# A change to a kernel

A Trainium2 kernel in raw Bass. Each change is traced through the code before it is run; then its result is given, and at the end why.

## The inputs

The reference program's inputs, by name, type and shape:

~~~text
L0_attn_x: float32 [2, 2048, 512]
L0_attn_norm_scale: float32 [512]
L0_attn_in_proj_w: float32 [512, 2312]
L0_attn_conv_weight: float32 [4, 1024]
L0_attn_conv_bias: float32 [1024]
L0_attn_A_log: float32 [8]
L0_attn_dt_bias: float32 [8]
L0_attn_D: float32 [1024]
L0_attn_out_proj_w: float32 [1024, 512]
L0_ffn_router_w: float32 [64, 512]
L0_ffn_router_bias: float32 [64]
L0_ffn_gate_w: float32 [64, 128, 512]
L0_ffn_up_w: float32 [64, 128, 512]
L0_ffn_down_w: float32 [64, 512, 128]
L0_ffn_sh_gate_w: float32 [2, 512, 512]
L0_ffn_sh_up_w: float32 [2, 512, 512]
L0_ffn_sh_down_w: float32 [2, 512, 512]
~~~

## The kernel

This version passes the check below. Parts that the changes do not touch are left out, as marked.

~~~python
from contextlib import ExitStack
import concourse.bass as bass
from concourse import mybir
ALU = mybir.AluOpType
ACT = mybir.ActivationFunctionType
F32 = mybir.dt.float32
F32R = mybir.dt.float32r
BF16 = mybir.dt.bfloat16
U32 = mybir.dt.uint32
AX_X = mybir.AxisListType.X
P = 128
BATCH, SEQ, D = 2, 2048, 512
T = BATCH * SEQ
KD = D // P
E, K, F, CAP = 64, 4, 128, 64
SLOTS = E * CAP
ROW = D + 2 * K + 1
# ... lines 18 to 24 left out
TR = BR // P
BS = 256
NS = T // BS
TS = BS // P
# ... lines 29 to 35 left out
EU = 3
# ... lines 37 to 46 left out
DI, NH, DS, CONV = 1024, 8, 128, 4
HP = DI // NH
CI = DI // P
BM = 256
NM = T // BM
TM = BM // P
XM = 3
LO_AT = 32
CR = LO_AT + NH
PROJ = 2 * DI + NH + 2 * DS
SPLIT_COL = NH + 6 * P
# ... lines 58 to 62 left out
def is_(n, value):
    return isinstance(n, int) and n == value
def wait(engine, sem, value):
    if not is_(value, 0):
        engine.wait_ge(sem, value)
def wait_apart(c, ne, *waits):
    waits = [(sem, value if isinstance(value, int) else ne.to_reg(value)) for sem, value in waits if not is_(value, 0)]
# ... lines 70 to 74 left out
class Region:
    def __init__(self, nc, tag, first):
        self.nc, self.tag, self.next = nc, tag, first
    def __call__(self, name, shape, dt=F32, like=None, past=0):
# ... lines 79 to 83 left out
        at = self.next
        self.next += (size + 31) // 32 * 32
        return self.nc.alloc_sbuf_tensor_at(f"{self.tag}_{name}", shape, dt, offset=at)
# ... lines 87 to 98 left out
def make_constants(nc, c, pool):
    built = c.built
    g = nc.gpsimd
    g.memset(c.ones[:], 1.0).then_inc(built, 1)
    g.memset(c.ident[:], 0.0).then_inc(built, 1)
# ... lines 104 to 107 left out
    g.memset(c.picks[:], 0.0).then_inc(built, 1)
# ... lines 109 to 111 left out
    g.affine_select(out=c.ident[:], in_=c.ident[:], compare_op=ALU.not_equal, fill=1.0, base=0,
                    pattern=[[-1, P]], channel_multiplier=1).then_inc(built, 1)
    g.affine_select(out=c.upto[:], in_=c.ones[:], compare_op=ALU.is_ge, fill=0.0, base=0,
                    pattern=[[1, P]], channel_multiplier=-1).then_inc(built, 1)
    g.affine_select(out=c.before[:], in_=c.ones[:], compare_op=ALU.is_ge, fill=0.0, base=-1,
# ... lines 117 to 119 left out
    g.affine_select(out=c.picks[:], in_=c.picks[:], compare_op=ALU.not_equal, fill=1.0, base=0,
# ... lines 121 to 124 left out
    g.affine_select(out=c.picks[:], in_=c.picks[:], compare_op=ALU.not_equal, fill=1.0, base=-LO_AT,
# ... lines 126 to 132 left out
    g.tensor_copy(c.ones_bf[:], c.ones[:]).then_inc(built, 1)
# ... lines 134 to 136 left out
def ffn(nc, tag, c, sems, src, acc, xg, turned, shw, routw, routb, ew, first_token, clear_slots, merge_all, prior=None):
# ... lines 138 to 146 left out
    with ExitStack() as ctx:
# ... lines 148 to 154 left out
        sb = Region(nc, tag, c.first_byte)
        w_hi, w_lo = sb("w_hi", [P, SHW], F32R), sb("w_lo", [P, SHW], F32R)
        w_at, gap = c.first_byte, LINE - 64
        sb = Region(nc, tag, c.first_byte + SHARED_AT)
        hts_hi, hts_lo = [None, None], [None, None]
        hts_hi[0], hts_lo[0] = sb("hts_hi0", [P, KD, BS], F32R, w_at, gap), sb("hts_lo0", [P, KD, BS], F32R, w_at, gap)
        sb = Region(nc, tag, c.first_byte + HS_AT)
# ... lines 162 to 188 left out
        rows = [ex(f"rows{u}", [P, ROW]) for u in range(EU)]
# ... lines 190 to 237 left out
        norms = lambda at: at // TS + 1 if at < TR else at // TR + 2
# ... lines 239 to 271 left out
        def sync(sp):
# ... lines 273 to 277 left out
            def load_pair(q):
# ... lines 279 to 287 left out
                sp.dma_start(rows[u][:], xg_q[q]).then_inc(rows_loaded[u], 16)
# ... lines 289 to 313 left out
            def load_router():
                sp.dma_start(r_raw, routw.rearrange("p (k e) -> p k e", k=KD)).then_inc(small_loaded, 16)
                sp.dma_start(rbias[:], routb.to_broadcast([P, E])).then_inc(small_loaded, 16)
# ... lines 317 to 379 left out
        def gpsimd(pool):
            g_ = nc.gpsimd
            def inv_std(r):
                for at, n in [(0, TS), (TS, TS)] if r == 0 else [(r * TR, TR)]:
                    pool.wait_ge(var_ready, norms(at))
                    g_.tensor_tensor(rstd[:, at:at + n], var_eps[:, at:at + n], c.neg_half[:, 0:n],
                                     ALU.pow).then_inc(rstd_ready, 1)
            def send_rows(r, first, count):
                if first == 0:
                    wait_apart(c, g_, (slots_cleared, 16 if clear_slots else 0), (slot_ready, r + 1))
                for at in range(first, first + count):
                    j = at // K
                    g_.indirect_dma_start(
                        out=xg, out_offset=bass.IndirectOffsetOnAxis(ap=slot_now[r % HR][:, at:at + 1], axis=0),
                        in_=hr[r % HR][:, j, :], in_offset=None, bounds_check=SLOTS - 1,
                        oob_is_err=False).then_inc(rows_sent[r % HR], 16)
            def clear_acc(i):
                first = (NR + 1) * BS
                n = (2 * HALF - first) // (CLEARS * P)
                at = first + i * n * P
                pool.dma_start(acc[at:at + n * P, :].rearrange("(p a) d -> p a d", p=P),
                               zeros[:, 0:D].unsqueeze(1).to_broadcast([P, n, D])).then_inc(acc_cleared, 16)
# ... lines 402 to 412 left out
            def merge(first, rows, done):
                pool.dma_start(acc[first:first + rows, :], acc[HALF + first:HALF + first + rows, :], accum_op=ALU.add,
# ... lines 415 to 417 left out
            def program():
# ... lines 419 to 422 left out
                if clear_slots:
                    n = SLOTS // P
                    pool.wait_ge(w_lo_done, PIECES)
                    pool.dma_start(xg.rearrange("(p a) d -> p (a d)", p=P).rearrange("p (n m) -> p n m", n=n),
                                   zeros[:, :].unsqueeze(1).to_broadcast([P, n, ROW])).then_inc(slots_cleared, 16)
# ... lines 428 to 482 left out
        def scalar(act):
            a = nc.scalar
            def split(o):
# ... lines 486 to 489 left out
                a.activation(w_hi[:, i * PIECE:(i + 1) * PIECE], stage[slot_of[o]], ACT.Copy).then_inc(w_hi_done, 1)
            def normed(b):
# ... lines 492 to 499 left out
                for j in range(TS):
                    at = b * TS + j
                    a.activation(hs[:, j, :], rows_of[:, j, :], ACT.Identity,
                                 bias=neg_mean[:, at:at + 1]).then_inc(hs_mid, 1)
                for j in range(TS):
                    at = b * TS + j
                    act.wait_ge(hs_mid, own(b) * TS - TS + j + 1)
                    a.activation(hs[:, j, :], hs[:, j, :], ACT.Identity,
                                 scale=rstd[:, at:at + 1]).then_inc(hs_ready, 1)
            def turned_s(b, half):
                act.wait_ge(ts_full, 2 * own(b) - 1 + half)
                a.activation(hts_hi[b % 2][:, 2 * half:2 * half + 2, :], turned_in(b, half)[:, :, :], ACT.Copy).then_inc(hts_hi_ready, 1)
# ... lines 512 to 516 left out
            def product_hi(i):
# ... lines 518 to 520 left out
                a.activation(act_hi[:, i % 2, :, :], prod[:, i % 2, :, :], ACT.Copy).then_inc(act_hi_ready, 1)
            def turned_r(r, k):
# ... lines 523 to 528 left out
                a.activation(htr_hi[:, k % 2, :], p_x0[:], ACT.Copy).then_inc(htr_hi_ready, 1)
            def turn_logits(r):
# ... lines 531 to 534 left out
                a.activation(logit_t[:], p_x1[:], ACT.Copy).then_inc(logit_t_ready, 1)
# ... lines 536 to 538 left out
            def rows_out(q):
                act.wait_ge(xt_full, q + 1)
                a.activation(xt[:, q % 2, :, :], p_x0[:, :].rearrange("p (k t) -> p k t", k=KD), ACT.Copy).then_inc(xt_ready, 1)
# ... lines 542 to 546 left out
            def expert_out(q):
# ... lines 548 to 550 left out
                a.activation(y[q % EY][:], p_x2[:], ACT.Copy).then_inc(y_ready, 1)
# ... lines 552 to 571 left out
            def program():
# ... lines 573 to 581 left out
                a.activation(r_both[:, :, 0, :], r_view, ACT.Copy).then_inc(r_split, 1)
# ... lines 583 to 617 left out
        def tensor(pe):
# ... lines 619 to 623 left out
            def turn_s(b, half):
# ... lines 625 to 627 left out
                for kk in range(2):
                    k = 2 * half + kk
                    for j in range(TS):
                        mm = t.matmul(turned_in(b, half)[:, kk, j * P:(j + 1) * P], hs[:, j, k * P:(k + 1) * P], c.ident[:],
# ... lines 632 to 667 left out
            def turn_r(r, k):
# ... lines 669 to 671 left out
                for j in range(TR):
                    mm = t.matmul(p_x0[:, j * P:(j + 1) * P], hr[r % HR][:, j, k * P:(k + 1) * P], c.ident[:],
# ... lines 674 to 701 left out
            def turn_rows(q):
                pe.wait_ge(rows_loaded[q % EU], 16 * (q // EU + 1))
                wait(pe, xt_ready, q)
                for k in range(KD):
                    mm = t.matmul(p_x0[:, k * P:(k + 1) * P], rows[q % EU][:, k * P:(k + 1) * P], c.ident[:],
# ... lines 707 to 718 left out
            def turn_prod(q):
                pe.wait_ge(eprod_ready, q + 1)
                wait(pe, pt_ready, q)
                t.matmul(p_x1[:, 2 * F:2 * F + P], eprod[:, q % 2, :], c.ident[:],
# ... lines 723 to 795 left out
        def vector(dve):
# ... lines 797 to 826 left out
            def norm_apply(r):
# ... lines 828 to 830 left out
                for j in range(TR):
                    at = r * TR + j
                    v.tensor_scalar(hr[u][:, j, 0:D], xr[:, j, :], mv[:, at, 0:1], rstd[:, at:at + 1],
# ... lines 834 to 839 left out
            def choose_best(r):
# ... lines 841 to 845 left out
                v.tensor_tensor(biased[:], p_logit, rbias[:].unsqueeze(1).to_broadcast([P, TR, E]), ALU.add)
                link(v.tensor_reduce(top_logit[:], p_logit, AX_X, ALU.max))
                v.tensor_tensor(expo[:], p_logit, top_logit[:].unsqueeze(2).to_broadcast([P, TR, E]),
# ... lines 849 to 856 left out
            def mark_chosen(r):
                link(v.tensor_tensor(
                    onehot[:].rearrange("p j k e -> p (j k) e"),
                    c.expert_no[:].unsqueeze(1).to_broadcast([P, TR * K, E]),
                    choice[:].rearrange("p j k -> p (j k)").unsqueeze(2).to_broadcast([P, TR * K, E]),
                    ALU.is_equal))
                with nc.allow_low_precision(reason="a sum of zeros and at most one 1"):
                    v.tensor_reduce(chosen[:], onehot[:].rearrange("p j k e -> p j e k"), AX_X,
                                    ALU.add).then_inc(chosen_ready, 1)
            def assign_slots(r):
# ... lines 867 to 871 left out
                link(v.tensor_tensor(picked[:], onehot[:], place[:].unsqueeze(2).to_broadcast([P, TR, K, E]), ALU.mult))
# ... lines 873 to 877 left out
            def assign_weights(r):
                u = r % HR
                dve.wait_ge(expo_ready, r + 1)
                link(v.tensor_tensor(picked[:], onehot[:], expo[:].unsqueeze(2).to_broadcast([P, TR, K, E]), ALU.mult))
# ... lines 882 to 884 left out
                v.tensor_tensor(hr[u][:, :, R_WEIGHT:R_WEIGHT + K], weight[:],
                                wsum[:].unsqueeze(2).to_broadcast([P, TR, K]), ALU.mult).then_inc(slot_ready, 1)
# ... lines 887 to 909 left out
            def know(q):
                u = q % EU
                token = rows[u][:, R_TOKEN:R_TOKEN + 1]
# ... lines 913 to 915 left out
                link(v.scalar_tensor_tensor(hit[:], rows[u][:, R_SLOT:R_SLOT + K], c.slot_no[:, q:q + 1],
                                            rows[u][:, R_WEIGHT:R_WEIGHT + K], ALU.is_equal, ALU.mult))
# ... lines 918 to 1014 left out
        f.sp, f.pool, f.act, f.pe, f.dve = (
            sync(nc.sync), gpsimd(nc.gpsimd), scalar(nc.scalar), tensor(nc.tensor), vector(nc.vector))
        f.up_full, f.down_done, f.acc_ready, f.added, f.ts_full, f.act_hi_ready, f.y_full = (
            up_full, down_done, acc_ready, added, ts_full, act_hi_ready, y_full)
        f.TURNED = 2 * own(NS - 1)
        f.BEFORE_LAST_ADDED, f.ALL_ADDED = block_added[NS - 2], ALL_ADDED
        return f
def mamba(nc, c, s, src, dst, ins, prior):
    src_b = src[0:T, :].rearrange("(b j p) d -> b p j d", p=P, j=TM)
    odd_b = src[HALF:HALF + T, :].rearrange("(b j p) d -> b p j d", p=P, j=TM)
    dst_b = dst.rearrange("(b j p) d -> b p j d", p=P, j=TM)
    DT0, B0, C0, SSM0, GATE0 = 0, NH, NH + DS, NH + 2 * DS, NH + 2 * DS + DI
    OUTC = 1024
    IN_PIECES, OUT_PIECES = len(IN_WIDTHS), CI * D // OUTC
    N_PIECES = IN_PIECES + OUT_PIECES
    B_PIECES = (PROJ - SPLIT_COL) // (2 * P)
    STAGES = 4
    SLOT_OF = [0, 1, 2, 3, 0, 1, 2, 3, 2, 0, 1, 0, 1, 0]
    UPFRONT = IN_PIECES - 1
    SSM_PIECE, GATE_PIECE = 2, 2 + CI // 2
    HALO = CONV - 1
    CLEARED = len([name for name in prior.sems if name not in OWN])
    JOBS = 5 + 2 * CI
    J_DT, J_C, J_B, J_TOK, J_CUM = 0, 1, 2, 3, 6
    J_SSM = [4, 5, 7, 8, 9, 10, 11, 12]
    J_GATE = list(range(13, 21))
    IN_X, IN_Y = [J_GATE[2], J_GATE[3]], [None, J_GATE[4]]
    RING = [job for job in range(JOBS) if job not in IN_X + IN_Y]
    with ExitStack() as ctx:
        def ps(name, shape, dt=F32):
            return ctx.enter_context(nc.psum_tensor(f"m_{name}", shape, dt))
        def sem(name):
            return s(f"m_{name}")
        sb = Region(nc, "m", c.first_byte + ROUTED_AT)
        w_at, gap = c.first_byte, LINE - 64
        wi_a = (sb("wi_a_hi", [P, KD, SPLIT_COL - NH], F32R, w_at), sb("wi_a_lo", [P, KD, SPLIT_COL - NH], F32R, w_at))
        w_dt = sb("w_dt", [P, KD, CR], F32R)
        h, bt = sb("h", [P, TM, D]), sb("bt", [P, BM])
        ht_hi, ht_lo = sb("ht_hi", [P, KD, BM], F32R, w_at, gap), sb("ht_lo", [P, KD, BM], F32R, w_at, gap)
        sb.next += (w_at - sb.next) % LINE
        both, x = Region(nc, "m", sb.next), [None] * XM
        stage = [sb("stage0", [P, KD * 2 * P]), sb("stage1", [P, KD * 2 * P])]
        y_hi, y_lo = [both("y_hi0", [P, CI, P], F32R)], [both("y_lo0", [P, CI, P], F32R)]
        nscale, convw, convb, dskip = sb("nscale", [P, KD]), sb("convw", [P, CI, CONV]), sb("convb", [P, CI]), sb("dskip", [P, CI])
        dtb, a_neg = sb("dtb", [P, NH]), sb("a_neg", [P, NH])
# ... lines 1060 to 1066 stand in the diff
        dtraw = tok[:, TM * P:]
        dtv, nabs, dt, la = sb("dtv", [P, TM, NH]), sb("nabs", [P, TM, NH]), sb("dt", [P, TM, NH]), sb("la", [P, TM, NH])
# ... lines 1069 to 1078 stand in the diff
        wi_b_hi = sb("wi_b_hi", [P, B_PIECES, KD, 2 * P], F32R)
        wo_hi = sb("wo_hi", [P, CI, D], F32R)
        both = Region(nc, "m", sb.next)
        gate = sb("gate", [P, CI, BM])
        y_hi.append(both("y_hi1", [P, CI, P], F32R))
        y_lo.append(both("y_lo1", [P, CI, P], F32R))
        wi_b = wi_b_hi, sb("wi_b_lo", [P, B_PIECES, KD, 2 * P], F32R)
        wo_lo = sb("wo_lo", [P, CI, D], F32R)
        xt = sb("xt", [P, CI, BM])
        sb = Region(nc, "m", c.first_byte + SHARED_AT)
        both = Region(nc, "m", sb.next)
        ssm = sb("ssm", [P, CI, HALO + BM])
        stage += [both("stage2", [P, KD * 2 * P]), both("stage3", [P, KD * 2 * P])]
        sb = Region(nc, "m", c.first_byte + HS_AT)
        x[2], x[1] = sb("x2", [P, TM, D]), sb("x1", [P, TM, D])
        cdec_both = sb("cdec", [P, TM, NH, P])
        decay_both = sb("decay", [P, TM, NH, P])
        cdec, decay = [cdec_both[:, j, :, :] for j in range(TM)], [decay_both[:, j, :, :] for j in range(TM)]
        xdt_both = sb("xdt", [P, TM, NH, HP])
        xdt = [xdt_both[:, j, :, :] for j in range(TM)]
        xs, state = sb("xs", [P, NH, HP]), sb("state", [P, NH, HP])
        def wi(first, n):
            if first == DT0:
                return w_dt[:, :, 0:NH], w_dt[:, :, LO_AT:CR]
            if first < SPLIT_COL:
                return [part[:, :, first - NH:first - NH + n] for part in wi_a]
            i, at = divmod(first - SPLIT_COL, 2 * P)
            return [part[:, i, :, at:at + n] for part in wi_b]
        p_x, p_y, p_cr, p_ab = (ps(name, [P, 2, 512]) for name in ("p_x", "p_y", "p_cr", "p_ab"))
        def ab_of(job):
            for bank, jobs in ((p_x, IN_X), (p_y, IN_Y)):
                if job in jobs:
                    return bank[:, jobs.index(job), :]
            return p_ab[:, RING.index(job) % 2, :]
        heads = lambda t: t[:, :, :].rearrange("p b (h q) -> p (b h) q", q=P)
        wide = lambda t: t[:, :, :].rearrange("p b (h q) -> p (b h) q", q=BM)
        HH = NH // 2
        flat = lambda t: t[:, :, :].rearrange("p a b -> p (a b)")
        piece_loaded = [sem(f"piece_loaded{i}") for i in range(STAGES)]
        small_loaded, w_hi_done, w_lo_done = sem("small_loaded"), sem("w_hi_done"), sem("w_lo_done")
        a_exp, set_up, gap_set = sem("a_exp"), sem("set_up"), sem("gap_set")
        x_loaded, x_stored = [sem(f"x_loaded{u}") for u in range(XM)], [sem(f"x_stored{u}") for u in range(XM)]
        x_added, odd_loaded = [sem(f"x_added{u}") for u in range(XM)], sem("odd_loaded")
        var_ready, inv_ready, h_ready = sem("var_ready"), sem("inv_ready"), sem("h_ready")
        t_full, ht_hi_ready, ht_ready = sem("t_full"), sem("ht_hi_ready"), sem("ht_ready")
# ... lines 1124 to 1126 left out
        pick_ready, cum_t_ready, cum_hi_ready, cum_lo_ready = (
            sem("pick_ready"), sem("cum_t_ready"), sem("cum_hi_ready"), sem("cum_lo_ready"))
# ... lines 1129 to 1139 left out
        def piece(i):
            at = stage[SLOT_OF[i]]
            if i < IN_PIECES:
                first, n = sum(IN_WIDTHS[:i]), IN_WIDTHS[i]
                hi, lo = wi(first, n)
                return ins["winp"][:, KD * first:KD * (first + n)], KD * n, [
                    (at[:, k * n:(k + 1) * n], hi[:, k, :], lo[:, k, :], nscale[:, k:k + 1]) for k in range(KD)]
            cols = slice((i - IN_PIECES) * OUTC, (i - IN_PIECES + 1) * OUTC)
            return ins["wout"][:, cols], OUTC, [(at[:, 0:OUTC], flat(wo_hi)[:, cols], flat(wo_lo)[:, cols], None)]
# ... lines 1149 to 1151 left out
        def sync(sp):
# ... lines 1153 to 1159 left out
            def early():
# ... lines 1161 to 1164 left out
                sp.dma_start(dtb[:], ins["dtb"].to_broadcast([P, NH])).then_inc(small_loaded, 16)
                sp.dma_start(a_neg[:], ins["alog"].to_broadcast([P, NH])).then_inc(small_loaded, 16)
# ... lines 1167 to 1193 left out
        def gpsimd(pool):
# ... lines 1195 to 1211 left out
            def block_(n):
                def decay_state(j):
                    pool.wait_ge(etot_ready, n * TM + j + 1)
                    pool.wait_ge(state_ready, n * TM + j + 1)
                    g.tensor_tensor(state_dec[:], state[:], etot[:, j, :].unsqueeze(2).to_broadcast([P, NH, HP]),
                                    ALU.mult).then_inc(state_dec_ready, 1)
                def decay_inputs(j):
# ... lines 1219 to 1221 left out
                    g.tensor_tensor(xs[:], xdt[j][:], to_end[:, j, :].unsqueeze(2).to_broadcast([P, NH, HP]),
                                    ALU.mult).then_inc(xs_ready, 1)
                decay_state(0)
                for i in range(2):
                    pool.wait_ge(cdec_exp, n * 2 + i + 1)
                    part = cdec_both[:, :, i * HH:(i + 1) * HH, :]
                    g.tensor_tensor(part, part, ct[:, :].rearrange("p (j t) -> p j t", j=TM).unsqueeze(2).to_broadcast(
                        [P, TM, HH, P]), ALU.mult).then_inc(cdec_ready, 1)
                if n + 2 < NM:
                    add_odd(n + 2)
                if not is_(n, NM - 1):
                    inv_std(n + 1)
                else:
                    phase.follow.pool.early()
                decay_inputs(0)
                if not is_(n, NM - 1):
                    decay_inputs(1)
                    decay_state(1)
            def first():
                pool.wait_ge(x_loaded[0], 16)
                pool.wait_ge(odd_loaded, 16)
            def early():
                inv_std(0)
            def program():
                add_odd(1)
                for n in range(NM):
                    if n == 4:
                        clear_prior()
                    block_(n)
            part = Names()
            part.first, part.early, part.program = first, early, program
            return part
        def scalar(act):
            a = nc.scalar
            def split(i):
                act.wait_ge(piece_loaded[SLOT_OF[i]], 16 * uses(i))
                for at, hi, _, scale in piece(i)[2]:
                    ins_ = a.activation(hi, at, ACT.Identity if scale is not None else ACT.Copy,
                                        **({"scale": scale} if scale is not None else {}))
                ins_.then_inc(w_hi_done, 1)
            def turned(n):
                for r in range(2):
                    act.wait_ge(t_full, n * 2 + r + 1)
                    a.activation(ht_hi[:, 2 * r:2 * r + 2, :], p_cr[:, r, :].rearrange("p (k t) -> p k t", k=2),
                                 ACT.Copy).then_inc(ht_hi_ready, 1)
            def copy_job(n, job, out, rows=P):
                act.wait_ge(ab_full, n * JOBS + job + 1)
                cols = out.free_size()
                part = ab_of(job)[0:rows, 0:cols]
                a.activation(out, part if len(out.shape) == 2 else part.rearrange("p (j q) -> p j q", j=out.shape[1]),
# ... lines 1272 to 1278 stand in the diff
            def tokens_out(n):
                wait(act, s_full, n * TM)
                copy_job(n, J_TOK, tok[:, :])
            def softplus(n):
                act.wait_ge(nabs_ready, n + 1)
                a.activation(nabs[:], nabs[:], ACT.Exp).then_inc(soft_exp, 1)
                act.wait_ge(soft_exp, n + 1)
                a.activation(nabs[:], nabs[:], ACT.Ln, bias=c.ones[:, 0:1]).then_inc(soft_ready, 1)
            def block_(n):
                def ssm_job(m):
                    act.wait_ge(ab_full, n * JOBS + J_SSM[m] + 1)
                    if m == 0:
                        act.wait_ge(halo_ready, n + 1)
                        wait(act, y_ready, n * TM)
                    a.activation(xt[:, m, :], ab_of(J_SSM[m])[:, 0:BM], ACT.Identity,
                                 bias=convb[:, m:m + 1], scale=convw[:, m, HALO:CONV]).then_inc(tap_ready, 1)
                    a.activation(ssm[:, m, HALO:], ab_of(J_SSM[m])[:, 0:BM], ACT.Copy).then_inc(ab_free, 1)
                    if is_(n, 0) and UPFRONT + m < N_PIECES:
                        split(UPFRONT + m)
                ssm_job(0)
                ssm_job(1)
                wait(act, diff_ready, n * (TM * NH))
                act.wait_ge(ab_full, n * JOBS + J_CUM + 1)
                wait(act, cum_lo_ready, n)
                a.activation(cum_t[:], ab_of(J_CUM)[0:NH, BM:2 * BM], ACT.Copy).then_inc(cum_t_ready, 1)
                copy_job(n, J_CUM, cum[:, :, :, :].rearrange("p a j h -> p (a j h)"))
                act.wait_ge(cum_t_ready, n + 1)
                wait(act, cr_full, n * TM)
                a.activation(cum_rows[0:NH, :], cum_t[:], ACT.Copy).then_inc(cum_hi_ready, 1)
                wait_apart(c, a, (ab_free, n * JOBS + J_CUM + 1), (state_dec_ready, n * TM))
                a.activation(etot[:, 0, :], cum[:, 1, 0, :], ACT.Exp, bias=c.cut[:, n:n + 1]).then_inc(etot_ready, 1)
                a.activation(etot[:, 1, :], cum[:, 1, 1, :], ACT.Exp).then_inc(etot_ready, 1)
                act.wait_ge(to_end_ready, n + 1)
                a.activation(to_end[:], to_end[:], ACT.Exp).then_inc(ends_ready, 1)
                ssm_job(2)
                def carried(i):
                    wait_apart(c, a, (cr_full, n * 2 + i + 1), (y_full, n * TM))
                    for j in range(TM):
                        bias = {"bias": c.cut[:, n:n + 1]} if j == 0 else {}
                        ins_ = a.activation(cdec[j][:, i * HH:(i + 1) * HH, :], wide(p_cr)[:, :, j * P:(j + 1) * P],
                                            ACT.Exp, **bias)
                    ins_.then_inc(cdec_exp, 1)
                def within(i):
                    act.wait_ge(diff_ready, (n * 2 + i) * NH + NH)
# ... lines 1323 to 1328 left out
                def gate_job(m):
                    if m == 0:
                        wait(act, out_full, n * TM)
                    copy_job(n, J_GATE[m], gate[:, m, :])
# ... lines 1333 to 1346 left out
                silu_half(1)
                for m in range(6, CI):
                    gate_job(m)
                if is_(n, NM - 1):
                    act.wait_ge(cleared, CLEARED)
                    phase.follow.act.early(0)
                act.wait_ge(ab_free, n * JOBS + J_GATE[7] + 1)
                a.activation(gate[:], gate[:], ACT.Silu).then_inc(gate_ready, 1)
                if not is_(n, NM - 1):
                    turned(n + 1)
                    head(n + 1)
                else:
                    phase.follow.act.early(1)
                for j in range(TM):
                    more = j == 1 and n + 1 < NM
                    if more:
                        tokens_out(n + 1)
                    act.wait_ge(y_gated, n * TM + j + 1)
                    if j == 0 and n > 0:
                        act.wait_ge(out_full, n * TM - 1)
                    a.activation(y_hi[j][:], xt[:, :, j * P:(j + 1) * P], ACT.Copy).then_inc(y_hi_ready, 1)
                    if more:
                        softplus(n + 1)
                if is_(n, NM - 1):
                    phase.follow.act.early(2)
            def early(u):
                if u == 0:
                    act.wait_ge(small_loaded, 96)
                    a.activation(a_neg[:], a_neg[:], ACT.Exp).then_inc(a_exp, 1)
                    a.activation(w_dt[:, :, NH:LO_AT], c.ones[:, 0:LO_AT - NH].unsqueeze(1).to_broadcast([P, KD, LO_AT - NH]),
                                 ACT.Copy, scale=0.0).then_inc(gap_set, 1)
                    split(0)
                    split(1)
                    split(2)
                if u == 1:
                    split(3)
                    freed(0)
                    split(4)
                    split(5)
                if u == 2:
                    freed(1)
                    split(6)
                    split(7)
                if u == 3:
# ... lines 1391 to 1399 stand in the diff
                head(0)
                tokens_out(0)
                softplus(0)
                act.wait_ge(prior.down_done, NS * UN)
                act.wait_ge(prior.added, prior.BEFORE_LAST_ADDED)
                for n in range(NM):
                    block_(n)
            part = Names()
            part.early, part.program = early, program
            return part
        def tensor(pe):
            t = nc.tensor
            def three(out, l_hi, l_lo, r_hi_, r_lo_, first, last):
                t.matmul(out, l_hi, r_hi_, start=first, stop=False)
                t.matmul(out, l_hi, r_lo_, start=False, stop=False)
                return t.matmul(out, l_lo, r_hi_, start=False, stop=last)
            def turn(n):
                pe.wait_ge(h_ready, n * TM + TM)
                wait(pe, diff_ready, n * (TM * NH))
                for k in range(KD):
                    for j in range(TM):
                        mm = t.matmul(p_cr[:, k // 2, (k % 2) * BM + j * P:(k % 2) * BM + (j + 1) * P],
                                      h[:, j, k * P:(k + 1) * P], c.ident[:], is_transpose=True,
                                      start=True, stop=True)
                    if k % 2:
                        mm.then_inc(t_full, 1)
            def ab(n, job):
                if job in IN_X:
                    wait(pe, out_ready, n * TM)
                elif job in IN_Y:
                    wait(pe, y_read, n * TM)
                else:
                    at = RING.index(job)
                    before = n * JOBS + RING[at - 2] - (JOBS if at < 2 else 0)
                    if before >= 0:
                        pe.wait_ge(ab_free, before + 1)
                return ab_of(job)
            def project_dt(n):
                if is_(n, 0):
                    pe.wait_ge(w_lo_done, 1)
                    pe.wait_ge(gap_set, 1)
                out = ab(n, J_DT)[0:CR, 0:BM]
                for k in range(KD):
                    for part in (ht_hi, ht_lo):
                        mm = t.matmul(out, w_dt[:, k, :], part[:, k, :], start=(k == 0 and part is ht_hi),
                                      stop=(k == KD - 1 and part is ht_lo))
                mm.then_inc(ab_full, 1)
            def project(n, job, col):
                if is_(n, 0):
                    pe.wait_ge(w_lo_done, (col - NH) // (2 * P) + 2)
                out = ab(n, job)[:, 0:BM]
                hi, lo = wi(col, P)
                for k in range(KD):
                    mm = three(out, hi[:, k, :], lo[:, k, :],
                               ht_hi[:, k, :], ht_lo[:, k, :], k == 0, k == KD - 1)
                mm.then_inc(ab_full, 1)
            def to_tokens(n):
                pe.wait_ge(ab_free, n * JOBS + J_B + 1)
# ... lines 1458 to 1464 stand in the diff
                mm.then_inc(ab_full, 1)
            def cumulate(n):
                pe.wait_ge(la_ready, n + 1)
                out = ab(n, J_CUM)
                for i, m in enumerate((c.upto, c.ones)):
# ... lines 1470 to 1476 stand in the diff
                    pe.wait_ge(prior.acc_ready, NS * TS)
                wait(pe, y_read, n * TM)
                for j in range(TM):
                    tokens = slice(j * P, (j + 1) * P)
                    mm = t.matmul(p_y[:, 0, tokens], bt[:, tokens], ct[:, tokens], start=True, stop=True)
                mm.then_inc(cb_full, 1)
            def spread(n, i):
                if i == 0:
                    pe.wait_ge(state_ready, n * TM + 1)
                    pe.wait_ge(pick_ready, 1)
                    pe.wait_ge(cum_lo_ready, n + 1)
                else:
# ... lines 1489 to 1495 stand in the diff
                pe.wait_ge(xt_ready, n * 2 + 2)
                if j == 0:
                    wait(pe, out_ready, n * TM)
                    pe.wait_ge(ab_free, n * JOBS + J_GATE[3] + 1)
                else:
                    pe.wait_ge(xdt_half, n + 1)
                for m in range(CI):
                    if j == 1 and m == CI // 2:
                        pe.wait_ge(xdt_ready, n * TM + 1)
                    mm = t.matmul(heads(p_x)[:, m, :], xt[:, m, j * P:(j + 1) * P], c.ident[:],
                                  is_transpose=True, start=True, stop=True)
                mm.then_inc(xtr_full, 1)
            def y_product(n, j):
                pe.wait_ge(xdt_ready, n * TM + j + 1)
                pe.wait_ge(decay_ready, n * TM + j + 1)
                pe.wait_ge(cdec_ready, n * 2 + 2)
                pe.wait_ge(state_ready, n * TM + j + 1)
                if j == 0:
                    pe.wait_ge(ab_free, n * JOBS + J_GATE[4] + 1)
                    pe.wait_ge(cb_ready, n + 1)
                wait(pe, y_read, n * TM + j)
                for hd in range(NH):
                    out = heads(p_y)[:, hd, :]
                    t.matmul(out, xdt[j][:, hd, :], decay[j][:, hd, :], start=True, stop=False)
                    mm = t.matmul(out, state[:, hd, :], cdec[j][:, hd, :], start=False, stop=True)
                mm.then_inc(y_full, 1)
            def state_product(n, j):
                pe.wait_ge(xs_ready, n * TM + j + 1)
                if is_(n, NM - 1) and j == 0:
                    pe.wait_ge(diff_ready, (n * TM + TM) * NH)
                elif j == 0:
                    pe.wait_ge(ht_ready, (n + 1) * 2 + 2)
                else:
                    pe.wait_ge(state_ready, n * TM + j + 1)
                for b in range(2):
                    mm = t.matmul(p_cr[:, b, :], btok[:, j, :],
                                  xs[:, :, :].rearrange("p h q -> p (h q)")[:, b * 512:(b + 1) * 512],
                                  start=True, stop=True)
                mm.then_inc(s_full, 1)
            def out_product(n, j):
                pe.wait_ge(y_ready, n * TM + j + 1)
                if is_(n, 0):
                    pe.wait_ge(w_lo_done, N_PIECES)
                if j == 0:
                    pe.wait_ge(xdt_ready, n * TM + TM)
# ... lines 1541 to 1549 left out
            def block_(n):
# ... lines 1551 to 1556 left out
                if not is_(n, 0):
# ... lines 1558 to 1568 left out
                if not is_(n, NM - 1):
# ... lines 1570 to 1573 left out
                if not is_(n, NM - 1):
# ... lines 1575 to 1596 left out
        def vector(dve):
# ... lines 1598 to 1603 left out
            def split(i):
                dve.wait_ge(w_hi_done, i + 1)
                for at, hi, lo, scale in piece(i)[2]:
                    if scale is not None:
                        ins_ = v.scalar_tensor_tensor(lo, at, scale, hi.bitcast(F32), ALU.mult, ALU.subtract)
                    else:
                        ins_ = v.tensor_tensor(lo, at, hi.bitcast(F32), ALU.subtract)
                ins_.then_inc(w_lo_done, 1)
            def norm_stats(n):
# ... lines 1613 to 1619 left out
                for j in range(TM):
                    ins_ = v.bn_stats(stats[:, j, :], x[u][:, j, :])
                link(ins_)
                for j in range(TM):
                    ins_ = v.bn_aggr(mv[:, j, :], stats[:, j, :])
                link(ins_)
# ... lines 1626 to 1637 left out
            def norm_rest(n):
                u = n % XM
                dve.wait_ge(h_ready, n * TM + TM)
                for j in range(TM):
                    ins_ = v.tensor_scalar(x[u][:, j, :], x[u][:, j, :], one_inv[:, j:j + 1], mean_inv[:, j:j + 1],
                                           ALU.mult, ALU.subtract)
                link(ins_)
            def turned(n):
                for r in range(2):
                    dve.wait_ge(ht_hi_ready, n * 2 + r + 1)
                    v.tensor_tensor(ht_lo[:, 2 * r:2 * r + 2, :], p_cr[:, r, :].rearrange("p (k t) -> p k t", k=2),
                                    ht_hi[:, 2 * r:2 * r + 2, :].bitcast(F32), ALU.subtract).then_inc(ht_ready, 1)
            def time_steps(n):
                dve.wait_ge(ab_free, n * JOBS + J_TOK + 1)
                link(v.tensor_tensor(dtv[:], dtraw.rearrange("p (j h) -> p j h", j=TM),
                                     dtb[:].unsqueeze(1).to_broadcast([P, TM, NH]), ALU.add))
                v.scalar_tensor_tensor(nabs[:], dtv[:], -1.0, dtv[:], ALU.mult, ALU.min).then_inc(nabs_ready, 1)
            def decay_steps(n):
                dve.wait_ge(soft_ready, n + 1)
                dve.wait_ge(cr_full, n * TM)
                link(v.scalar_tensor_tensor(dt[:], dtv[:], 0.0, nabs[:], ALU.max, ALU.add))
                v.tensor_tensor(la[:], dt[:], a_neg[:].unsqueeze(1).to_broadcast([P, TM, NH]),
# ... lines 1660 to 1664 left out
            def cum_lo(n):
                dve.wait_ge(cum_hi_ready, n + 1)
                v.tensor_tensor(cum_rows[LO_AT:CR, :], cum_t[:], cum_rows[0:NH, :].bitcast(F32),
                                ALU.subtract).then_inc(cum_lo_ready, 1)
            def mask_cb(n):
                dve.wait_ge(cb_full, n + 1)
                v.tensor_tensor(cb[:], p_y[:, 0, 0:TM * P].rearrange("p (j t) -> p j t", j=TM),
                                c.upto[:].unsqueeze(1).to_broadcast([P, TM, P]), ALU.mult).then_inc(cb_ready, 1)
            def differences(n, i):
                dve.wait_ge(cdec_exp, n * 2 + i + 1)
                dve.wait_ge(y_full, n * TM)
                for at in range(HH):
                    hd = i * HH + at
                    for j in range(TM):
                        v.tensor_scalar(decay[j][:, hd, :], wide(p_cr)[:, at, j * P:(j + 1) * P], cum[:, 0, j, hd:hd + 1],
                                        0.0, ALU.subtract, ALU.min).then_inc(diff_ready, 1)
            def by_cb(n, j):
                dve.wait_ge(cb_ready, n + 1)
                dve.wait_ge(decay_exp, n * 2 + 2)
                v.tensor_tensor(decay[j][:], decay[j][:], cb[:, j, :].unsqueeze(1).to_broadcast([P, NH, P]),
                                ALU.mult).then_inc(decay_ready, 1)
            def convolve(n, m):
                dve.wait_ge(ab_free, n * JOBS + J_SSM[m] + 1)
                for i in range(HALO):
                    ins_ = v.scalar_tensor_tensor(xt[:, m, :], ssm[:, m, i:i + BM], convw[:, m, i:i + 1],
                                                  xt[:, m, :], ALU.mult, ALU.add)
                    if i < HALO - 1:
                        link(ins_)
                ins_.then_inc(conv_ready, 1)
                if is_(n, 0) and UPFRONT + m < N_PIECES:
                    split(UPFRONT + m)
            def times_dt(n, j):
                dve.wait_ge(xtr_full, n * TM + j + 1)
                if is_(n, 0):
# ... lines 1699 to 1702 left out
                for part in parts:
                    ins_ = v.tensor_tensor(xdt[j][:, part, :], heads(p_x)[:, part, :],
                                           dt[:, j, part].unsqueeze(2).to_broadcast([P, NH // len(parts), HP]), ALU.mult)
                    if j == 0 and part.start == 0:
                        ins_.then_inc(xdt_half, 1)
                ins_.then_inc(xdt_ready, 1)
            def skip_part(n, j):
                tokens = slice(j * P, (j + 1) * P)
                dve.wait_ge(y_full, n * TM + j + 1)
                for m in range(CI):
                    ins_ = v.scalar_tensor_tensor(xt[:, m, tokens], xt[:, m, tokens], dskip[:, m:m + 1],
                                                  heads(p_y)[:, m, :], ALU.mult, ALU.add)
                ins_.then_inc(y_read, 1)
# ... lines 1716 to 1724 left out
            def add_state(n, j):
                dve.wait_ge(s_full, n * TM + j + 1)
                dve.wait_ge(state_dec_ready, n * TM + j + 1)
                v.tensor_tensor(state[:], state_dec[:], heads(p_cr), ALU.add).then_inc(state_ready, 1)
# ... lines 1729 to 1752 left out
            def program():
# ... lines 1754 to 1760 left out
                for n in range(NM):
# ... lines 1762 to 1785 left out
                    by_cb(n, 1)
                    if more:
                        dve.wait_ge(conv_ready, n * CI + CI)
                        v.tensor_scalar(ssm[:, :, 0:HALO], ssm[:, :, BM:BM + HALO], c.keep[:, n + 1:n + 2], None,
                                        ALU.mult).then_inc(halo_ready, 1)
                        norm_apply(n + 1)
                    times_dt(n, 0)
                    if more:
                        turned(n + 1)
                    times_dt(n, 1)
                    if more:
                        norm_rest(n + 1)
                    skip_part(n, 0)
                    if more:
                        add_state(n, 0)
                        gated(n, 0)
                    else:
                        add_state(n, 0)
                        phase.follow.dve.early(1)
                        gated(n, 0)
                    halves(n, 0)
                    skip_part(n, 1)
                    gated(n, 1)
                    if more:
                        time_steps(n + 1)
                        add_state(n, 1)
                    halves(n, 1)
                    if more:
                        decay_steps(n + 1)
                    else:
                        phase.follow.dve.early(2)
                add_out(NM - 1, 0)
                add_out(NM - 1, 1)
            part = Names()
            part.early, part.program = early, program
            return part
        phase.sp, phase.pool, phase.act, phase.pe, phase.dve = (
            sync(nc.sync), gpsimd(nc.gpsimd), scalar(nc.scalar), tensor(nc.tensor), vector(nc.vector))
        phase.ab_full, phase.ab_free, phase.y_full, phase.y_read, phase.out_full, phase.out_ready, phase.x_stored = (
            ab_full, ab_free, y_full, y_read, out_full, out_ready, x_stored)
        phase.JOBS, phase.EARLY_USED = JOBS, (NM - 1) * JOBS + J_SSM[3] + 1
        phase.LAST_STORED = 16 * len(range((NM - 1) % XM, NM, XM))
        return phase
def build(nc, ins, out):
    with ExitStack() as ctx:
        def sb(name, shape, dt=F32):
            return ctx.enter_context(nc.sbuf_tensor(name, shape, dt))
        c = Names()
        c.ones, c.ident, c.upto = sb("ones", [P, P]), sb("ident", [P, P]), sb("upto", [P, P])
        c.before, c.ones_bf = sb("before", [P, P], BF16), sb("ones_bf", [P, P], BF16)
        c.expert_no, c.neg_half = sb("expert_no", [P, E]), sb("neg_half", [P, 8])
        c.keep, c.cut = sb("keep", [P, NM + 1]), sb("cut", [P, NM])
        c.fold, c.token_no = sb("fold", [P, E]), sb("token_no", [P, TILES])
        c.slot_no, c.spare_row = sb("slot_no", [P, PAIRS]), sb("spare_row", [P, 1])
        c.picks = sb("picks", [P, NH])
        c.first_byte = (nc.sbuf_base + 31) // 32 * 32
        after_ffn = nc.dram_tensor("after_ffn", (2 * HALF, D), F32).ap()
        after_mamba = nc.dram_tensor("after_mamba", (T, D), F32).ap()
        turned = nc.dram_tensor("turned_rows", (NS, P, 2, KD * BS), F32).ap()
        xg = nc.dram_tensor("slot_rows", (SLOTS, ROW), F32).ap()
        weights = (ins["shw"], ins["routw"], ins["routb"], ins["ew"])
        s = lambda name: ctx.enter_context(nc.semaphore(name))
        c.built, c.BUILT = s("constants_built"), 21
        with Phase(nc) as s:
            first = ffn(nc, "a", c, s, ins["x"], after_ffn, xg, turned, *weights, 0, True, False)
            state_space = first.follow = mamba(nc, c, s, after_ffn, after_mamba, ins, first)
            own = {name: s(f"{name}_b") for name in OWN}
            second = state_space.follow = ffn(nc, "b", c, lambda name: own.get(name, first.sems[name]), after_mamba, out,
                                              xg, turned, *weights, T, False, True, state_space)
            parts = first, state_space, second
            with nc.Block() as block:
                @block.sync
                def _(sp):
                    for part in parts:
                        part.sp.program()
                @block.gpsimd
                def _(pool):
                    make_constants(nc, c, pool)
                    for part in parts:
                        part.pool.program()
                @block.scalar
                def _(act):
                    for part in parts:
                        part.act.program()
                @block.tensor
                def _(pe):
                    for part in parts:
                        part.pe.program()
                @block.vector
                def _(dve):
                    for part in parts:
                        part.dve.program()
def layouts(np, inputs):
    g = {k: np.asarray(v) for k, v in inputs.items()}
    def by_slice(w, n):
        return w.reshape(n, P, -1).transpose(1, 0, 2).reshape(P, -1)
    gate = g["L0_ffn_sh_gate_w"].reshape(FS, D).T
# ... lines 1883 to 1922 left out
~~~

## The check

Each version is built for the chip and then run in the instruction-level simulator with its race detector on. The run must end, and the outputs must be finite and agree with the reference within bounds. A version can fail by a data race, a semaphore race, a deadlock, NaN or inf, wrong values, a read of memory that it has not written, or a refusal by the build. The simulator fills memory that was never written with NaN and refuses most reads of bytes that still belong to an earlier tile.

## Change 1, to the kernel above

~~~diff
--- before.py
+++ after.py
@@ -1060,7 +1060,7 @@
         assert sb.next <= prior.pairs_end
         x[0], ct = sb("x0", [P, TM, D]), sb("ct", [P, BM])
         early = sb.next
-        dtt = sb("dtt", [CR, BM])
+        dtt = sb("dtt", [P, BM])
         cum_t = Region(nc, "m", early)("cum_t", [NH, BM])
         tok = sb("tok", [P, TM * P + TM * NH])
         btok = tok[:, 0:TM * P].rearrange("p (j n) -> p j n", j=TM)
@@ -1069,10 +1069,10 @@
         stats, mv = sb("stats", [P, TM, 6]), sb("mv", [P, TM, 2])
         var2, inv2 = sb("var2", [P, 2, TM]), sb("inv2", [P, 2, TM])
         one_inv, mean_inv = sb("one_inv", [P, TM]), sb("mean_inv", [P, TM])
-        cum_rows = sb("cum_rows", [CR, BM], F32R)
+        cum_rows = sb("cum_rows", [P, BM], F32R)
         cb = sb("cb", [P, TM, P])
         cum = sb("cum", [P, 2, TM, NH])
-        pick = sb("pick", [CR, NH], F32R)
+        pick = sb("pick", [P, NH], F32R)
         to_end, etot = sb("to_end", [P, TM, NH]), sb("etot", [P, TM, NH])
         state_dec = sb("state_dec", [P, NH, HP])
         sb = Region(nc, "m", c.first_byte)
@@ -1272,7 +1272,7 @@
                              ACT.Copy).then_inc(ab_free, 1)
             def head(n):
                 wait(act, cum_lo_ready, n)
-                copy_job(n, J_DT, dtt[:, :], CR)
+                copy_job(n, J_DT, dtt[0:CR, :], CR)
                 wait(act, cdec_ready, n * TM)
                 copy_job(n, J_C, ct[:, :])
                 copy_job(n, J_B, bt[:, :])
@@ -1391,9 +1391,10 @@
                     turned(0)
                     freed(2)
                     split(8)
-                    a.activation(cum_rows[:].rearrange("p (j t) -> p j t", j=TM),
-                                 c.ones[0:CR, :].unsqueeze(1).to_broadcast([CR, TM, P]), ACT.Copy, scale=0.0)
-                    a.activation(pick[:], c.picks[0:CR, :], ACT.Copy).then_inc(pick_ready, 1)
+                    for rows in (cum_rows, dtt):
+                        a.activation(rows[:].rearrange("p (j t) -> p j t", j=TM),
+                                     c.ones[:, :].unsqueeze(1).to_broadcast([P, TM, P]), ACT.Copy, scale=0.0)
+                    a.activation(pick[:], c.picks[:], ACT.Copy).then_inc(pick_ready, 1)
             def freed(u):
                 act.wait_ge(prior.up_full, (NS - 1) * UN + u + 1)
             def program():
@@ -1458,7 +1459,7 @@
                 out = ab(n, J_TOK)
                 for j in range(TM):
                     at = TM * P + j * NH
-                    t.matmul(out[:, at:at + NH], dtt[:, j * P:(j + 1) * P], c.picks[0:CR, :], start=True, stop=True)
+                    t.matmul(out[:, at:at + NH], dtt[:, j * P:(j + 1) * P], c.picks[:], start=True, stop=True)
                 for j in range(TM):
                     mm = t.matmul(out[:, j * P:(j + 1) * P], bt[:, j * P:(j + 1) * P], c.ident[:],
                                   is_transpose=True, start=True, stop=True)
@@ -1470,7 +1471,8 @@
                     t.matmul(out[:, i * TM * NH:(i + 1) * TM * NH], m[:],
                              la[:, :, :].rearrange("p j h -> p (j h)"), start=True, stop=True)
                 for j in range(TM):
-                    mm = t.matmul(out[0:NH, BM + j * P:BM + (j + 1) * P], la[:, j, :], c.upto[:], start=True, stop=True)
+                    mm = t.matmul(out[:, BM + j * P:BM + (j + 1) * P], la[:, j, :].unsqueeze(1).to_broadcast([P, P // NH, NH]),
+                                  c.upto[:], start=True, stop=True)
                 mm.then_inc(ab_full, 1)
             def b_by_c(n):
                 if n == 0:
@@ -1489,7 +1491,7 @@
                     pe.wait_ge(diff_ready, (n * 2 + i) * NH)
                 for at in range(HH):
                     hd = i * HH + at
-                    mm = t.matmul(wide(p_cr)[:, at, :], pick[:, hd:hd + 1].to_broadcast([CR, P]),
+                    mm = t.matmul(wide(p_cr)[:, at, :], pick[:, hd:hd + 1].to_broadcast([P, P]),
                                   cum_rows[:, :], start=True, stop=True)
                 mm.then_inc(cr_full, 1)
             def x_to_tokens(n, j):
~~~

### Trace

**1. Hunks in order.**
- Allocation 1: `dtt` goes from `[CR, BM]` to `[P, BM]`, that is 40 to 128 partitions. `cum_t` still aliases its first byte.
- Allocation 2: `cum_rows` and `pick` go from CR to P partitions.
- `head`: the `J_DT` copy now targets `dtt[0:CR, :]`.
- `early(3)`: a loop zeroes all of `cum_rows` and `dtt`. `pick` is copied from all of `c.picks`.
- `to_tokens`: the contraction covers 128 rows of `dtt` and `c.picks`.
- `cumulate`: the stationary operand is `la[:, j, :]` repeated 16 times. The output is all 128 partitions of columns BM onward.
- `spread`: the contraction covers 128 rows of `pick` and `cum_rows`.

**2. Space.** The free sizes per partition are unchanged: 256·4 = 1024 bytes for `dtt` and for `cum_rows`, and 8·4 = 32 bytes for `pick`. `Region` advances by `(size + 31) // 32 * 32`; how `size` is formed is left out. A partition count should not enter it, since each `sb(...)` call takes a byte range for all partitions. Later offsets therefore stay put.

**3. Do other tiles use partitions 40 to 127 of these bytes?** Each `sb(...)` call takes a fresh byte range for all partitions. The one printed alias is `Region(nc, "m", early)("cum_t", [NH, BM])`, on partitions 0 to 7 of `dtt`. No other printed mamba tile is placed on these ranges.

**4. Contents of `dtt` over time.** In `early(3)`, ScalarE writes 0·1 = 0 to all 128 rows. `head(0)` writes rows 0 to 39 from PSUM. Rows 8 to 31 of that result are zero because `w_dt[:, :, NH:LO_AT]` is set with `scale=0.0`. Rows 40 to 127 keep zero.

In block 0, `cum_t` overwrites rows 0 to 7. `head(1)` restores rows 0 to 39 before `to_tokens(1)`. The same holds at n=7 and n=15. Neither writer touches rows 40 and up, so a single zeroing is enough for the 16 blocks.

**5. Can `cum_t` overwrite rows the wider matmul still reads?** The `cum_t` copy waits `ab_full >= n*JOBS + J_CUM + 1`, which is 7 at n=0. The `J_TOK` matmuls count as job 3. PE matmuls complete in program order, so the reads of `dtt` are over by then. For the next block, `head(n)` waits `cum_lo_ready >= n`, which covers VectorE's read of `cum_t`.

**6. Is the zeroing visible to PE in `to_tokens(0)`?** PE runs `pe.wait_ge(ab_free, n * JOBS + J_B + 1)`, here 3. ScalarE raises `ab_free` on the `J_DT`, `J_C` and `J_B` copies, all issued after the zeroing. The Trainium skill's PSUM page gives ScalarE a strict FIFO queue, and semaphore updates attached to engine instructions fire on completion. The third increment therefore follows the zeroing. The code before the change relies on the same kind of order for `cum_rows`: only the following `pick` copy increments `pick_ready`. This read is covered.

**7. The two ScalarE writes of `dtt` rows 0 to 39.** Nothing printed makes `head(0)` wait for the zeroing's own completion: `copy_job` waits for `ab_full`, and PE's `project_dt(0)` needs `w_lo_done` and `gap_set`, which come from earlier work. The pair is write after write on one strict FIFO engine, with the `pick` copy between the two. The copy reads PSUM and not `dtt`, so no stale value can be consumed. The stream order keeps the later data on top. A detector that wanted a semaphore for such a pair would be a remaining risk.

**8. Does the early write hit live bytes of the first phase?** Previously `dtt` was first written in `head(0)`; now the write comes in `early(3)`. That call follows `freed(2)`, which waits `prior.up_full >= (NS - 1) * UN + 3`. `cum_rows`, placed later in the same region, was already zeroed at this spot. `turned(0)` in the same call needs `h` made from `x[0]`, which sits just below `ct` and `dtt`, so the bytes around `dtt` are in mamba's hands by then. The first phase's allocations at these exact bytes are left out. The printed lines show no live reader.

**9. `pick` and `c.picks`.** `g.memset(c.picks[:], 0.0)` covers all partitions. The two visible selects place ones on the diagonal with base 0 and base `-LO_AT`, over all of `c.picks[:]`. With NH = 8 columns the ones would fall on rows 0 to 7 and 32 to 39, and the rest stays zero; part of the pattern lines is left out. With this, rows 40 to 127 add 0·0, finite and zero, provided the moving rows are finite.

**10. `cum_rows` in `spread`.** Rows 8 to 31 and 40 to 127 are zero from `early(3)`. Rows 0 to 7 come from ScalarE and rows 32 to 39 from `cum_lo`. PE waits `pick_ready >= 1` and `cum_lo_ready >= n + 1`, and `pick_ready` comes after both zero writes. The stationary `pick[:, hd:hd+1].to_broadcast([P, P])` is 128 by 128, matching 128 output partitions. Sums are unchanged: hi plus lo of row `hd`.

**11. `cumulate` shapes.** `la[:, j, :]` is `[128, 8]`; after `unsqueeze(1)` and the broadcast it is `[128, 16, 8]`, 128 stationary columns with steps 0 and 1. The output is `[128, 128]`. For j=0 it covers columns 256 to 383, and for j=1 columns 384 to 511, one 2 KiB bank. Output row r holds head r mod 8, so `ab_of(J_CUM)[0:NH, BM:2 * BM]` reads the same eight rows as before. The dtypes stay F32 on both sides. The SBUF page allows several free dimensions after the partition step, so two are legal.

**12. Bits and bank conflicts from the wider output.** Each matmul has `start=True`, which clears bits and not data over the bank. Columns 0 to 31 were finished by single-matmul groups and keep their data; no group is left open. The bank was already written on all 128 partitions by `m[:]`, so `ab`'s wait on `ab_free` covers the added quadrants. The next user waits for the `J_CUM` copy, which ScalarE issues after the copy into `cum_t`.

**13. New ScalarE forms.** `rows[:].rearrange("p (j t) -> p j t", j=TM)` gives `[128, 2, 128]`, and the source is `c.ones[:, :]` broadcast to that shape. All operands start at partition 0. The name `rows` is local, and the copy's call with `dtt[0:CR, :]` has free size 256, as before.

**14. Weighing.** Every widened read has a full writer: zeros for the padding, the old producers for live rows. The riskiest new access is the early zeroing of `dtt` and its 128-row read. The FIFO order plus `pe.wait_ge(ab_free, n * JOBS + J_B + 1)` closes the read. What remains open is the hidden earlier owner of the bytes and the same-engine overwrite. The forecast is a pass.

Verdict before the run: it passes the check (chance of passing: 86 in 100).

### Result

The version was refused by the build.

~~~text
AssertionError: matmul: the stationary operand (lhsT) lowers to [[16, 128], [0, 16], [1, 8]], which must be a [K, M] pattern with exactly one free dimension (got 3 dims including the partition dim); slice or rearrange lhsT so its free dims merge (the compiler back end: "RHS AP can only have one free dimension")
  line 1875, in _: part.pe.program()
  line 1594, in program: block_(n)
  line 1557, in block_: cumulate(n)
  line 1474, in cumulate: mm = t.matmul(out[:, BM + j * P:BM + (j + 1) * P], la[:, j, :].unsqueeze(1).to_broadcast([P, P // NH, NH]),
~~~

## Trying a fix

The build refuses the stationary operand of the second matmul loop in `cumulate`. `la[:, j, :]` is 128 partitions with row step 16 (TM * NH = 16 elements) and 8 adjacent head columns. `unsqueeze(1).to_broadcast([P, P // NH, NH])` puts a dimension of step 0 and count 16 before the one of step 1 and count 8, which is the printed `[[16, 128], [0, 16], [1, 8]]`. Steps 0 and 1 cannot merge, but a stationary operand may have only one free dimension. Step 11 wrongly called two legal. The change's `mm = t.matmul(out[:, BM + ...` line set this off. A repair needs one free dimension. A materialised 128-column copy would need new bytes and a producer, while `cum_t` reads only rows 0 to 7, so only this line returns to eight columns. The stationary `pick[:, hd:hd + 1].to_broadcast([P, P])` in `spread` has one free dimension, and the other widened contractions stay.

~~~diff
--- before.py
+++ after.py
@@ -1472,6 +1472,5 @@
                              la[:, :, :].rearrange("p j h -> p (j h)"), start=True, stop=True)
                 for j in range(TM):
-                    mm = t.matmul(out[:, BM + j * P:BM + (j + 1) * P], la[:, j, :].unsqueeze(1).to_broadcast([P, P // NH, NH]),
-                                  c.upto[:], start=True, stop=True)
+                    mm = t.matmul(out[0:NH, BM + j * P:BM + (j + 1) * P], la[:, j, :], c.upto[:], start=True, stop=True)
                 mm.then_inc(ab_full, 1)
             def b_by_c(n):
~~~

The operand becomes 128 partitions by one run of eight columns, and its eight output rows are those `cum_t` reads. Semaphore counts and space stay as they were. The refusal may have hidden a second fault: the early zeroing of `dtt` could meet a left-out owner of those bytes, or be reported against the `J_DT` copy that follows on ScalarE. Queue order and the neighbouring zeroing of `cum_rows` speak against both, so a pass is likely. Chance of passing: 85 in 100.

The patched version failed with a data race.

~~~text
RaceCondition: Single-core race (core 0)
WRITE(m_dtt_135) without proper synchronization with prior op WRITE(m_dtt_135) which is Activation instruction #357, but this WRITE is only synchronized with Activation instructions through #351.
Prior Instruction I-3988 : ACT Activation out=[dt.float32@m_dtt_135_set:[[256, 128], [1, 256]]] in=[dt.float32@ones_set:[[128, 128], [0, 2], [1, 128]], 0, 0, 0] func=ActivationFunctionType.Copy 
Current Instruction I-3991 : ACT Activation wait:S[m_ab_full]>=1 out=[dt.float32@m_dtt_135_set:[[256, 40], [1, 256]]] in=[dt.float32@m_p_ab_set:[[1024, 40], [1, 256]], 0, 1, 0] func=ActivationFunctionType.Copy  update:S[m_ab_free]++1
~~~

### A second try, on top of the first

The first fault is gone: the build accepts `cumulate`, and the race it hid now shows. Activation #357, I-3988, is the zeroing of all 128 rows of `dtt` in `early(3)`. I-3991, the `J_DT` copy of `head(0)`, writes 40 of those rows and waits only for `m_ab_full` >= 1, which orders it behind Activation instructions through #351. This is the risk step 7 left open. The change added the zeroing through `for rows in (cum_rows, dtt):`, and queue order alone does not satisfy the detector. The `pick` copy issued right after the zeroing raises `pick_ready`, so a wait for 1 before `head(0)` covers both zero writes. PE already relies on that count for `cum_rows`. Later heads follow this one, so one wait suffices; `cum_rows` has its own wait through `cum_t_ready`.

~~~diff
--- before.py
+++ after.py
@@ -1399,4 +1399,5 @@
                 act.wait_ge(prior.up_full, (NS - 1) * UN + u + 1)
             def program():
+                act.wait_ge(pick_ready, 1)
                 head(0)
                 tokens_out(0)
~~~

The wait stands behind the `pick` copy in ScalarE's own stream, so its increment is already issued and no cycle arises. `pick_ready` is raised once and PE's wait for 1 is unchanged. The completion of `pick` follows that of the zeroing, so the `J_DT` copy, and the `cum_t` copy after it, become ordered. A left-out earlier owner of the bytes remains the main risk, though the report named only the zeroing as the prior write. Chance of passing: 88 in 100.

The patched version passed the check.

The pass confirms both edits together on the simulator; the patched version was not run on a chip. The patch cures the refusal and the race for the check. It gives up the full-width stationary operand and output in `cumulate`, while the 128-row contractions in `to_tokens` and `spread` stay. The first forecast trusted queue order over `dtt`, and the next run refuted that. The added wait was not tested alone. It answers the detector's report; neither run shows that a chip would let these two writes of one ScalarE queue land out of order. The call of `early(3)` is in left-out lines; that it comes before `head(0)` is borne out by the report, where the zeroing is the prior instruction, and by the pass.

## Why change 1 failed

The rule comes from the message: a stationary operand has one free dimension. Two free dimensions, each longer than one element, merge only if the outer step equals the inner count times the inner step, here 8. Before the change, `la[:, j, :]` alone was one unit-step run.

The run after the first try showed a second fault. The detector wants a later ScalarE write of the same bytes ordered behind the completion of the earlier one, also when both are on ScalarE. Before the change `dtt` had no zeroing, so no such pair existed in `head(0)`. `cum_rows` already had one, ordered by `act.wait_ge(cum_t_ready, n + 1)`.

On a chip. The build refuses this version, so no program exists and nothing reaches a chip.

The trace in hindsight. Step 11 went wrong. It found "steps 0 and 1" and then closed on "The SBUF page allows several free dimensions after the partition step, so two are legal". A general allowance for operands was taken for the rule of this one.

The printed matmuls gave a hint. Their other stationary operands have one free dimension: `w_dt[:, k, :]`, `xdt[j][:, hd, :]`, `dtt[:, j * P:(j + 1) * P]`, and even the broadcast `pick[:, hd:hd + 1].to_broadcast([P, P])`, a single step-0 run.

The column count and bank arithmetic of steps 11 and 12 holds. Step 7 saw that nothing printed made `head(0)` wait for the zeroing, and named a detector that would want a semaphore. Step 14 kept the same-engine overwrite open but still forecast a pass. Once the refusal was gone, that overwrite was the race. The wait that orders `cum_rows` behind its own zeroing was the hint that `dtt` needed one too. The left-out earlier owner of the bytes, also held open, did not show as a fault in the patched version.

To carry over. When a change repeats a slice to widen a matmul's stationary operand, write out its step and count pairs and check that all free dimensions merge into one; a step-0 repeat in front of a run longer than one element does not. When it adds an early zeroing of a tile, find the wait that orders the next write of those bytes behind it, also on the same engine.
